# A change to a kernel

A Trainium2 kernel in Tile. Each change is traced through the code before it is run; then its result is given, and at the end why.

## The inputs

From the reference program:

~~~python
kernel_name = 'mk_sandwich_d2_jaxref_r8_be8f3e'
~~~

The reference program's inputs, by name, type and shape:

~~~text
L0_attn_x: float32 [4, 1024, 128]
L0_attn_Wqkv: float32 [384, 128]
L0_attn_Wout: float32 [128, 128]
L0_ffn_w_ln1: float32 [128]
L0_ffn_Wq: float32 [128, 1024]
L0_ffn_Wkva: float32 [128, 48]
L0_ffn_Wkvb: float32 [16, 512]
L0_ffn_Wo: float32 [1024, 128]
L0_ffn_w_ln2: float32 [128]
L0_ffn_Wgate: float32 [128, 8]
L0_ffn_expert_bias: float32 [8]
L0_ffn_Wg: float32 [8, 128, 64]
L0_ffn_Wu: float32 [8, 128, 64]
L0_ffn_Wd: float32 [8, 64, 128]
L0_ffn_sWg: float32 [1, 128, 64]
L0_ffn_sWu: float32 [1, 128, 64]
L0_ffn_sWd: float32 [1, 64, 128]
L1_attn_w_qkv: float32 [128, 384]
L1_ffn_U1: float32 [128, 32]
L1_ffn_V1: float32 [32, 512]
L1_ffn_b1: float32 [512]
L1_ffn_U2: float32 [512, 32]
L1_ffn_V2: float32 [32, 128]
L1_ffn_b2: float32 [128]
~~~

## The kernel

This version passes the check below. Parts that the changes do not touch are left out, as marked.

~~~python
import math
from collections import deque
from contextlib import ExitStack
import concourse.bass as bass
import concourse.tile as tile
from concourse import mybir
from concourse._compat import with_exitstack
from concourse.masks import make_identity
F32 = mybir.dt.float32
AF = mybir.ActivationFunctionType
ALU = mybir.AluOpType
AX = mybir.AxisListType
PSUM = bass.MemoryType.PSUM
P = 128
B, T, D = 4, 1024, 128
NT = T // P
H = 16
NG = 4
DK = 8
EPS = 1e-5
E, I = 8, 64
R = 16
NEG = -1e30
LEAST = -3e38
LIGHT, SPARE, RING = range(3)
class Task:
    def __init__(self, gen, pieces=0):
        self.gen = gen
        self.left = pieces
        self.done = False
        self.kind = None
        self.ready = 0
    def look(self, step=0):
        if self.kind is None and not self.done:
            self.piece(step)
        return self.kind
    def piece(self, step=0):
        before, said = self.kind, next(self.gen, None)
        if before is not None:
            self.left = max(0, self.left - 1)
        if said is None:
            self.done = True
            return
        self.kind, wait = said if isinstance(said, tuple) else (said, 1 if before else 0)
        self.ready = step + wait
    def finish(self):
        while not self.done:
            self.piece()
def free_size(x):
    n = 1
    for d in x.shape[1:]:
        n *= d
    return n
class Metered:
    def __init__(self, engine, name, owed):
        self.engine, self.name, self.owed = engine, name, owed
# ... lines 57 to 60 left out
        def counted(*args, **kw):
            if self.name == "PE":
                moving = args[1] if op == "transpose" else kw["rhs"]
                weights = args[1] if op == "transpose" else kw["lhsT"]
                rows, cols = (-(-n // 32) / 4 for n in (weights.shape[0], free_size(weights)))
                n = 128 if op == "transpose" else 2 * free_size(moving)
                self.owed["PE"] += 0.833 * n * rows * cols
            elif self.name in self.owed:
                n = max(free_size(x) for x in (*args, *kw.values()) if hasattr(x, "shape"))
                self.owed[self.name] += 190 + n * (0.82 if self.name == "ACT" else 0.45 if op == "tensor_scalar" else 1.04)
            return call(*args, **kw)
        return counted
class MeteredCore:
    def __init__(self, nc):
        self.owed = {"PE": 0.0, "ACT": 0.0, "DVE": 0.0}
        self.tensor = Metered(nc.tensor, "PE", self.owed)
        self.scalar = Metered(nc.scalar, "ACT", self.owed)
        self.vector = Metered(nc.vector, "DVE", self.owed)
        self.gpsimd, self.sync = nc.gpsimd, nc.sync
    def pass_step(self):
        gone, self.owed["PE"] = self.owed["PE"], 0.0
        for e in ("ACT", "DVE"):
            self.owed[e] = min(max(0.0, self.owed[e] - gone - 400), 3000.0)
    def behind(self):
        return max(self.owed["ACT"], self.owed["DVE"]) - self.owed["PE"]
@with_exitstack
def sandwich(ctx: ExitStack, tc: tile.TileContext, a: dict, out: bass.AP):
    nc = MeteredCore(tc.nc)
    ET = mybir.EngineType
    ctx.enter_context(tc.manual_schedule(engines={ET.PE, ET.Activation, ET.DVE, ET.Pool, ET.SP}))
    const = ctx.enter_context(tc.tile_pool(name="const", bufs=1))
    pool1 = ctx.enter_context(tc.tile_pool(name="pool1", bufs=1))
    pool2 = ctx.enter_context(tc.tile_pool(name="pool2", bufs=2))
    pool3 = ctx.enter_context(tc.tile_pool(name="pool3", bufs=3))
    pool4 = ctx.enter_context(tc.tile_pool(name="pool4", bufs=4))
    pool6 = ctx.enter_context(tc.tile_pool(name="pool6", bufs=6))
    ps_s = ctx.enter_context(tc.tile_pool(name="ps_s", bufs=3, space=PSUM))
    ps_av = ctx.enter_context(tc.tile_pool(name="ps_av", bufs=1, space=PSUM))
    ps_m = ctx.enter_context(tc.tile_pool(name="ps_m", bufs=1, space=PSUM))
    def ctile(shape, name):
        return const.tile(shape, F32, tag=name, name=name)
    def mtile(name):
        return ps_m.tile([P, 512], F32, tag="m", name=name)
    def rtile(name):
        return ps_s.tile([P, 2, 512], F32, tag="s", name=name)
    xs = []
    for b in range(B):
        xb = ctile([P, NT, D], f"x{b}")
# ... lines 109 to 113 left out
    wqkv_n = pool2.tile([P, 4, D], F32, tag="ta", name="wqkv_n")
# ... lines 115 to 119 left out
    def later(**kw):
        loads.append(kw)
    def load_later(shape, src, name):
        t = ctile(shape, name)
        later(out=t, in_=src)
        return t
    col = lambda v: v.rearrange("(p o) -> p o", o=1)
    stage = pool1.tile([P, 5 * 512], F32, tag="h", name="stage")
# ... lines 128 to 154 left out
    u1, v1 = ctile([P, 2, 32], "u1"), ctile([64, 512], "v1")
# ... lines 156 to 158 left out
    b1 = load_later([P, 4], a["L1_ffn_b1"].rearrange("(f p) -> p f", p=P), "b1")
# ... lines 160 to 174 left out
    minus_half = ctile([P, NT], "minus_half")
# ... lines 176 to 195 left out
    def clear(t):
        nc.gpsimd.memset(t, 0.0)
        nc.gpsimd.tensor_tensor(t[:, 1], t[:, 1], one_row.to_broadcast([P, T]), ALU.add)
    clear(strips[0])
    vs = [ctile([P, NT, H * (DK + 1) + 32 - DK - 1], f"vals{i}") for i in range(2)]
    def by_head(v, t):
        return v[:, t, 0 : H * (DK + 1)].rearrange("p t (h d) -> p t h d", h=H)
    def ones_behind(v):
        nc.gpsimd.memset(v, 0.0)
        for t in range(2):
            nc.gpsimd.memset(by_head(v, slice(4 * t, 4 * t + 4))[:, :, :, DK : DK + 1], 1.0)
    def prepare_weights():
# ... lines 208 to 235 left out
        blocks = pool1.tile([P, NG, 4, R], F32, tag="attT", name="blocks")
# ... lines 237 to 244 left out
        wqn_T = pool1.tile([P, NG, P], F32, tag="y1", name="wqn_T")
        wqn = pool2.tile([P, NG, P], F32, tag="ta", name="wqn")
# ... lines 247 to 278 left out
    def stats(src, mv, ts=range(NT)):
        for i in ts:
            yield LIGHT, 0 if i > ts[0] else 1
            st = pool3.tile([P, 6], F32, tag="st", name="st")
            nc.vector.bn_stats(st, src[:, i, :])
            nc.vector.bn_aggr(mv[:, i, :], st)
    def new_stats():
        return pool4.tile([P, NT, 2], F32, tag="mv", name="mv")
    def inv_root(v, tag="rs", ts=range(NT)):
        rs = pool4.tile([P, NT], F32, tag=tag, name="rs")
        t = slice(ts[0], ts[-1] + 1)
        nc.vector.tensor_scalar(rs[:, t], v[:, t], EPS, None, ALU.add)
        nc.gpsimd.tensor_tensor(rs[:, t], rs[:, t], minus_half[:, t], ALU.pow)
        return rs
    def scaled(dst, src, rs, mean=None, on_act=True, ts=range(NT)):
        for i in ts:
            yield LIGHT, 0 if i > ts[0] else 2
            if i == ts[0] and mean is not None and on_act:
                nb = pool4.tile([P, NT], F32, tag="nb", name="nb")
# ... lines 298 to 304 left out
            else:
                nc.scalar.activation(o, x, AF.Identity, bias=nb[:, i : i + 1], scale=r)
    def normed(dst, src, on_act=True, ts=range(NT)):
        mv = new_stats()
        yield from stats(src, mv, ts)
        rs = inv_root(mv[:, :, 1], ts=ts)
        yield from scaled(dst, src, rs, mv[:, :, 0], on_act, ts)
    def add_normed(b, y, on_act=True):
        yield LIGHT
        t = pool1.tile([P, NT, D], F32, tag="xm", name="ynorm")
        yield from normed(t, y, on_act)
        for c in range(2):
            yield LIGHT
            half = slice(4 * c, 4 * c + 4)
            nc.gpsimd.tensor_tensor(xs[b][:, half], xs[b][:, half], t[:, half], ALU.add)
    def transposed(dst, srcs, weight=None):
        ps = rtile("ps_t")
        for i, src in enumerate(srcs):
            nc.tensor.transpose(ps[:, i // 4, (i % 4) * P : (i % 4 + 1) * P], src, ident)
        flat = ps.rearrange("p c x -> p (c x)")[:, 0 : P * len(srcs)]
        if weight is None:
            nc.scalar.copy(dst, flat)
        else:
            nc.scalar.activation(dst, flat, AF.Copy, scale=weight)
    def tiles(t):
        return [t[:, i, :] for i in range(NT)]
    def new_xT(name, tag="xT"):
        return pool2.tile([P, T], F32, tag=tag, name=name)
    def normed_transposed(b, xT, tag, on_act=True):
        yield LIGHT
        xn = pool1.tile([P, NT, D], F32, tag=tag, name="xn")
        yield from normed(xn, xs[b], on_act)
        yield RING, 1
        transposed(xT, tiles(xn))
    def product(w, xT, name):
        ps = rtile(name)
        n = w.shape[1]
        for c in range(2):
            nc.tensor.matmul(ps[0:n, c, :], lhsT=w, rhs=xT[:, 512 * c : 512 * c + 512], start=True, stop=True)
        return ps[0:n].rearrange("p c x -> p (c x)")
    def project(packed, w, xT, copy):
        yield RING, 1
        t = pool2.tile([P, T], F32, tag=f"packed{len(packed)}", name="packed")
        packed.append(t)
        copy(t, product(w, xT, "ps_p"))
    def spread8(n, packed, g):
        t = strips[n % 3]
        for half, src in enumerate(packed):
            for j in range(4):
                nc.sync.dma_start(
                    out=t[32 * j : 32 * j + DK, half, :], in_=src[32 * g + DK * j : 32 * g + DK * j + DK, :]
                )
        return t
    def values8(v, xT, w, copy):
        yield RING
        ps = rtile("ps_v")
        for i in range(NT):
            nc.tensor.matmul(
                ps[:, i // 4, (i % 4) * P : (i % 4 + 1) * P], lhsT=xT[:, i * P : (i + 1) * P], rhs=w,
                start=True, stop=True,
            )
        copy(
            by_head(v, slice(0, NT))[:, :, :, 0:DK],
            ps.rearrange("p c (t h d) -> p (c t) h d", t=4, h=H),
        )
    def head8(v, kt, h):
        return v[:, kt, (DK + 1) * h : (DK + 1) * h + 32]
    def negated_rows(mx, h, places):
        yield LIGHT
        neg = pool2.tile([P, 4, 4], F32, tag="neg", name="neg")
        nc.vector.tensor_reduce(neg, mx.rearrange("p t a j c -> p t (a j) c"), AX.X, ALU.max, negate=True)
        yield SPARE, 1
        ps = mtile("ps_n")
        nc.tensor.transpose(ps[0:16, 0:P], neg.rearrange("p q j -> p (q j)"), ident)
        nT = pool2.tile([16, P], F32, tag="nT", name="nT")
# ... lines 380 to 386 left out
    def out_projection(attT, w, c, evacuate):
        ps = mtile("ps_o")
        n = w.shape[1]
        for i in range(4):
            tok = slice(i * P, (i + 1) * P)
            for g in range(n):
                nc.tensor.matmul(
                    ps[:, i * P : (i + 1) * P], lhsT=attT[:, g, tok], rhs=w[:, g, :], start=g == 0, stop=g == n - 1
                )
        evacuate(c, ps.rearrange("p (i e) -> p i e", i=4))
    def to_tokens(num, dst, width, ps, n=4):
        for i in range(n):
            nc.tensor.transpose(ps[:, i * P : (i + 1) * P], num[:, i * P : (i + 1) * P], ident)
        ps4 = ps[:, 0 : n * P].rearrange("p (i j r) -> p i j r", i=n, j=4)
        rec = pool2.tile([P, 4, 4], F32, tag="rec3", name="rec3")[:, 0:n]
        nc.vector.reciprocal(rec, ps4[:, :, :, width])
        nc.vector.tensor_tensor(
            dst.rearrange("p i (j d) -> p i j d", j=4), ps4[:, :, :, 0:width],
            rec.unsqueeze(3).to_broadcast([P, n, 4, width]), ALU.mult,
        )
    step_now = [0]
    def strips_free(n):
        return 24 * (n - 2)
    class First:
        width, has_max, scale, pieces = DK, False, float(1.0 / math.sqrt(DK)), (21, 21)
        def __init__(self, b):
            self.b = b
            self.att_free = False
        def begin(self, xn, c):
            cols, ts = slice(512 * c, 512 * c + 512), range(4 * c, 4 * c + 4)
            x, mv = xs[self.b], self.mv
# ... lines 418 to 447 left out
        def take_in(self):
            self.xT = new_xT("xT1")
            self.unit = {}
            if self.b == 0:
                xn = pool1.tile([P, NT, D], F32, tag="xn", name="xn")
                self.packed = [pool2.tile([P, T], F32, tag=f"packed{s}", name="packed") for s in range(2)]
# ... lines 454 to 466 left out
        def prepare(self, g, n):
            yield LIGHT
            if n == 0:
                return
            if n == 1:
                self.second.finish()
            if 0 < n < 3:
                clear(strips[n])
            assert step_now[0] >= strips_free(n)
            self.unit[g] = spread8(n, self.packed, g)
        def rows(self, g, pp, jj):
            t = self.unit[g]
            r = slice(32 * (2 * pp + jj), 32 * (2 * pp + jj) + 32)
            return t[r, 0], t[r, 1]
        def values(self, g, kt, j):
            return head8(self.v, kt, 4 * g + j)
        def clip(self, o):
            nc.vector.tensor_scalar(o, o, float(math.exp(10.0)), float(math.exp(-10.0)), ALU.min, ALU.max)
        def result(self, g, h):
            if g == 0 and h == 0:
                self.att = pool2.tile([P, NT, D], F32, tag="y", name="att1")
            return self.att[:, 4 * h : 4 * h + 4, 32 * g : 32 * g + 32]
        def tail(self):
            b = self.b
            yield RING
            attT = pool1.tile([P, T], F32, tag="attT", name="att1T")
            transposed(attT, tiles(self.att))
            self.att_free = True
            yield RING, 1
            y = pool1.tile([P, NT, D], F32, tag="y1", name="y1")
            ps = rtile("ps_o")
            for i in range(NT):
                nc.tensor.matmul(
                    ps[:, i // 4, (i % 4) * P : (i % 4 + 1) * P], lhsT=attT[:, i * P : (i + 1) * P], rhs=w1[:, 3],
                    start=True, stop=True,
                )
            nc.vector.tensor_copy(y.rearrange("p n e -> p (n e)"), ps.rearrange("p c x -> p (c x)"))
            yield from add_normed(b, y, on_act=False)
    def roped(dst, w, xT):
        n = w.shape[1]
        rb = pool1.tile([P, T], F32, tag="rb", name="rb")
        nc.scalar.copy(rb[0:n], product(w, xT, "pa"))
        for o in range(2):
            nc.sync.dma_start(out=swapped[o:n:2, :], in_=rb[1 - o : n : 2, :])
        nc.vector.tensor_tensor(dst[0:n], rb[0:n], cos[0:n], ALU.mult)
        for c in range(2):
            yield LIGHT, 2 * (1 - c)
            cols = slice(512 * c, 512 * c + 512)
            nc.gpsimd.tensor_tensor(swapped[0:n, cols], swapped[0:n, cols], sin[0:n, cols], ALU.mult)
            nc.gpsimd.tensor_tensor(dst[0:n, cols], dst[0:n, cols], swapped[0:n, cols], ALU.add)
    class Second:
        width, has_max, scale, pieces = R, True, 0.125, (21, 75)
        def __init__(self, b):
            self.b = b
        def take_in(self):
# ... lines 522 to 525 left out
            mv = self.mv = pool3.tile([P, NT, 2], F32, tag="mv2", name="mv2")
            yield from stats(xs[b], mv)
            rs = self.rs = inv_root(mv[:, :, 1], "rs2")
            yield LIGHT, 2
            ms = pool2.tile([P, NT], F32, tag="ms", name="ms")
            nc.vector.tensor_tensor(ms, rs, rs, ALU.mult)
            nc.vector.tensor_tensor(ms, ms, mv[:, :, 1], ALU.mult)
            r2 = inv_root(ms)
            yield LIGHT, 2
            nc.vector.tensor_tensor(r2, r2, rs, ALU.mult)
            xr = pool1.tile([P, NT, D], F32, tag="xn", name="xr")
            yield from scaled(xr, xs[b], r2, mv[:, :, 0])
            yield RING, 1
            self.xT = new_xT("xT2")
            transposed(self.xT, tiles(xr), wln1)
            yield SPARE, 1
            self.v = pool2.tile([P, NT, 32], F32, tag="v2", name="v2l")
            nc.gpsimd.memset(self.v[:, :, R : R + 1], 1.0)
            nc.gpsimd.memset(self.v[:, :, R + 1 : 32], 0.0)
            ps = mtile("ps_v2")
            for kt in range(NT):
                nc.tensor.matmul(
                    ps[:, kt * R : (kt + 1) * R], lhsT=self.xT[:, kt * P : (kt + 1) * P], rhs=wkva[:, 0:R],
                    start=True, stop=True,
                )
            nc.scalar.copy(self.v[:, :, 0:R], ps[:, 0 : NT * R].rearrange("p (t c) -> p t c", t=NT))
        def prepare(self, g, n):
            if g == 0:
                yield RING
                self.kT = pool2.tile([P, T], F32, tag="packed0", name="kT2")
                ps = product(wkl.rearrange("p j r -> p (j r)"), self.xT, "ps_l")
                nc.scalar.activation(self.kT, ps, AF.Identity, bias=one_row2)
                yield RING, 1
                rp = pool2.tile([P, T], F32, tag="packed1", name="rpk")
# ... lines 560 to 563 left out
            if g % 2 == 0:
                yield RING
                lat = self.lat = pool1.tile([P, T], F32, tag="lat", name="lat")
                nc.scalar.copy(lat, product(w2l[:, 4 * g : 4 * g + 8].rearrange("p h r -> p (h r)"), self.xT, "ps_l"))
            yield RING, 1
            rp = pool2.tile([P, T], F32, tag="packed1", name="rp")
# ... lines 570 to 582 left out
        def rows(self, g, pp, jj):
            r = slice(64 * jj, 64 * jj + 64)
            return self.unit[g][r, pp], self.kT[r]
        def values(self, g, kt, j):
            return self.v[:, kt, :]
        def clip(self, o):
            pass
        def negate(self, g, h, mx):
            return negated_rows(mx, h, [self.unit[g][R:P:64, pp] for pp in range(2)])
        def result(self, g, h):
            if g == 0 and h == 0:
                self.att = [pool2.tile([P, 4, H * R], F32, tag="y", name=f"att2{c}") for c in range(2)]
            return self.att[h][:, :, 64 * g : 64 * g + 64]
        def tail(self):
            b = self.b
            yield LIGHT
            x2 = pool1.tile([P, NT, D], F32, tag="y1", name="x2")
            yield from scaled(x2, xs[b], self.rs, self.mv[:, :, 0])
            def residual(c, ps):
                t = slice(4 * c, 4 * c + 4)
                nc.vector.tensor_tensor(x2[:, t, :], ps, x2[:, t, :], ALU.add)
            for c in range(2):
                yield RING
                attT = pool1.tile([P, 2, 512], F32, tag="attT", name="attT2")
# ... lines 607 to 612 left out
                out_projection(attT, w2o, c, residual)
            mv = new_stats()
            yield from stats(x2, mv)
            ms = pool2.tile([P, NT], F32, tag="ms", name="ms")
            nc.vector.tensor_tensor(ms, mv[:, :, 0], mv[:, :, 0], ALU.mult)
            nc.vector.tensor_tensor(ms, ms, mv[:, :, 1], ALU.add)
            rs = inv_root(ms)
            xr = pool1.tile([P, NT, D], F32, tag="xm", name="xr2")
            yield from scaled(xr, x2, rs)
            yield RING, 1
            xT = pool1.tile([P, T], F32, tag="xT4", name="xTe")
# ... lines 624 to 626 left out
            h = pool1.tile([P, 5, 512], F32, tag="h", name="h")
            def gated(h, ps):
                th = pool2.tile([P, 512], F32, tag="ta", name="th")
                nc.scalar.activation(th, ps[:, 0, :], AF.Tanh, scale=0.5)
                sg = pool2.tile([P, 512], F32, tag="tb", name="sg")
                nc.vector.scalar_tensor_tensor(sg, th, 1.0, ps[:, 0, :], ALU.add, ALU.mult)
                nc.vector.tensor_tensor(h, sg, ps[:, 1, :], ALU.mult)
            yield RING, 1
            ps = rtile("pgu")
            for k, w in enumerate((swg, swu)):
                for c in range(2):
                    nc.tensor.matmul(
                        ps[I * c : I * c + I, k, :], lhsT=w, rhs=xT[:, 512 * c : 512 * c + 512], start=True, stop=True,
                        tile_position=(0, I * c),
                    )
            gated(h[:, 4, :], ps)
            for c in range(2):
                for pr in range(4):
                    both = lambda w: w[:, 2 * pr : 2 * pr + 2].rearrange("p e i -> p (e i)")
                    yield RING, 1
                    ps = rtile("pgu")
                    for k, w in enumerate((wg, wu)):
                        nc.tensor.matmul(
                            ps[:, k, :], lhsT=both(w), rhs=xT[:, 512 * c : 512 * c + 512], start=True, stop=True
                        )
                    gated(h[:, pr, :], ps)
                    if pr in (1, 3):
                        yield RING, 1
                        pc = rtile("pc")
                        for k in range(2):
                            r, e = slice(32 * k, 32 * k + E), 2 * (pr - 1 + k)
                            nc.tensor.matmul(
                                pc[:, k, :], lhsT=e_sel[r, e : e + 2].rearrange("p e i -> p (e i)"), rhs=combT[c][r],
                                start=True, stop=True,
                            )
                        nc.vector.tensor_tensor(h[:, pr - 1 : pr + 1, :], h[:, pr - 1 : pr + 1, :], pc, ALU.mult)
                yield SPARE, 1
                py = mtile("py")
                half = slice(I * c, I * c + I)
                toks = [slice(i * P, (i + 1) * P) for i in range(4)]
                for i, tok in enumerate(toks):
                    nc.tensor.matmul(py[:, tok], lhsT=h[half, 4, tok], rhs=swd[half], start=i == 0, stop=False)
                for i, tok in enumerate(toks):
                    for pr in range(4):
                        nc.tensor.matmul(
                            py[:, tok], lhsT=h[:, pr, tok], rhs=wd[:, pr, :], start=False, stop=i == 3 and pr == 3
                        )
                t = slice(4 * c, 4 * c + 4)
                nc.vector.tensor_tensor(
                    x2[:, t, :], py.rearrange("p (i e) -> p i e", i=4), x2[:, t, :], ALU.add
                )
            yield from add_normed(b, x2)
    def gates(xT, combT):
        yield SPARE, 1
        ps = mtile("ps_g")
        for i in range(NT):
            nc.tensor.matmul(
                ps[:, i * E : (i + 1) * E], lhsT=xT[:, i * P : (i + 1) * P], rhs=wgate, start=True, stop=True
            )
        g8 = lambda name: pool1.tile([P, NT, E], F32, tag=name, name=name)
        g1 = lambda name: pool1.tile([P, NT], F32, tag=name, name=name)
        over = lambda t: t.unsqueeze(2).to_broadcast([P, NT, E])
        lg = g8("lg")
        nc.vector.tensor_tensor(
            lg, ps[:, 0 : NT * E].rearrange("p (t e) -> p t e", t=NT),
            ebias.unsqueeze(1).to_broadcast([P, NT, E]), ALU.add,
        )
        yield LIGHT
# ... lines 695 to 700 left out
        tot = g1("tot")
        nc.vector.tensor_reduce(tot, pe, AX.X, ALU.add)
        rtot = g1("rtot")
        nc.vector.reciprocal(rtot, tot)
        pr = g8("pr")
        nc.vector.tensor_tensor(pr, pe, over(rtot), ALU.mult)
        mine = pr.unsqueeze(3).to_broadcast([P, NT, E, E])
        other = pr.unsqueeze(2).to_broadcast([P, NT, E, E])
        gt = pool2.tile([P, NT, E, E], F32, tag="ta", name="gt")
        eq = pool2.tile([P, NT, E, E], F32, tag="tb", name="eq")
        nc.vector.tensor_tensor(gt, other, mine, ALU.is_gt)
        nc.vector.tensor_tensor(eq, other, mine, ALU.is_equal)
        yield LIGHT
        nc.vector.tensor_tensor(eq, eq, tri.unsqueeze(1).to_broadcast([P, NT, E, E]), ALU.mult)
        nc.vector.tensor_tensor(gt, gt, eq, ALU.add)
        rank = g8("rank")
        nc.vector.tensor_reduce(rank, gt, AX.X, ALU.add)
        yield LIGHT
        kept = g8("kept")
        nc.vector.tensor_scalar(kept, rank, 1.5, 0.5, ALU.is_lt, ALU.mult)
        nc.vector.tensor_tensor(kept, kept, pr, ALU.mult)
        two = g1("two")
        nc.vector.tensor_reduce(two, kept, AX.X, ALU.add)
        nc.vector.tensor_scalar(two, two, 2.0, None, ALU.mult)
        rtwo = g1("rtwo")
        nc.vector.reciprocal(rtwo, two)
        comb = pool1.tile([P, NT, 5, E], F32, tag="comb", name="comb")
        nc.vector.tensor_tensor(
            comb, kept.unsqueeze(2).to_broadcast([P, NT, 5, E]),
            rtwo.unsqueeze(2).unsqueeze(3).to_broadcast([P, NT, 5, E]), ALU.mult,
        )
        yield (RING, 1)
        ps = rtile("ps_ct")
        for i in range(NT):
            nc.tensor.transpose(
                ps[0 : 5 * E, i // 4, (i % 4) * P : (i % 4 + 1) * P], comb[:, i].rearrange("p c e -> p (c e)"), ident
            )
        for c in range(2):
            combT.append(pool2.tile([P, 512], F32, tag="pT", name="combT")[0 : 5 * E])
            nc.scalar.copy(combT[c], ps[0 : 5 * E, c, :])
    def low_rank_in(ps, xT):
        n = free_size(xT)
        nc.tensor.matmul(ps[0:64, :], lhsT=u1.rearrange("p k r -> p (k r)"), rhs=xT, start=True, stop=True)
        pT = pool2.tile([P, 512], F32, tag="pT", name="pT")
        nc.scalar.copy(pT[0:64, 0:n], ps[0:64, :])
        return pT
    def low_rank_out(pq, h, f):
        r = slice(32 * f, 32 * f + 32)
        nc.tensor.matmul(pq[r, :], lhsT=u2[:, f, :], rhs=h, start=True, stop=True, tile_position=(0, 32 * f))
    def back_to_features(y, po, qT):
        n = y.shape[1]
        for i in range(n):
            tok = slice(i * P, (i + 1) * P)
            nc.tensor.matmul(po[:, tok], lhsT=qT[:, tok], rhs=v2, start=True, stop=True)
        nc.vector.tensor_tensor(
            y, po.rearrange("p (i e) -> p i e", i=n), b2.unsqueeze(1).to_broadcast([P, n, D]), ALU.add
        )
    class Third:
        width, has_max, scale, pieces = DK, True, float(1.0 / math.sqrt(DK)), (21, 74)
        def __init__(self, b):
            self.b = b
            self.att_free = False
        def take_in(self):
            self.unit = {}
            self.xT = new_xT("xT3")
            yield from normed_transposed(self.b, self.xT, "xn")
            self.packed = []
            for s in range(2):
                yield from project(self.packed, w3[:, s], self.xT, nc.scalar.copy)
            self.v = vs[self.b % 2]
            yield from values8(self.v, self.xT, w3[:, 2], nc.scalar.copy)
        def prepare(self, g, n):
            yield LIGHT
            if n < 2 * B * NG + 3:
                clear(strips[n % 3])
            assert step_now[0] >= strips_free(n)
            t = spread8(n, self.packed, g)
            for j in range(4):
                nc.sync.dma_start(
                    out=t[32 * j + DK : 32 * j + DK + 1, 0].rearrange("o (q c) -> o q c", q=NT),
                    in_=no_max[j : j + 1].unsqueeze(1).to_broadcast([1, NT, P]),
                )
            self.unit[g] = t
        def rows(self, g, pp, jj):
            t = self.unit[g]
            r = slice(32 * (2 * pp + jj), 32 * (2 * pp + jj) + 32)
            return t[r, 0], t[r, 1]
        def values(self, g, kt, j):
            return head8(self.v, kt, 4 * g + j)
        def clip(self, o):
            pass
        def negate(self, g, h, mx):
            return negated_rows(mx, h, [self.unit[g][DK:P:32, 0]])
        def result(self, g, h):
            if g == 0 and h == 0:
                self.y = pool2.tile([P, NT, D], F32, tag="y", name="y3")
            return self.y[:, 4 * h : 4 * h + 4, 32 * g : 32 * g + 32]
        def tail(self):
            b = self.b
            yield from add_normed(b, self.y)
            self.att_free = True
            xT = pool1.tile([P, T], F32, tag="xT4", name="xT4")
            yield from normed_transposed(b, xT, "xm")
            y = pool1.tile([P, NT, D], F32, tag="y1", name="y4")
            for c in range(2):
                yield SPARE, 1
                pT = low_rank_in(mtile("ps_r"), xT[:, 512 * c : 512 * c + 512])
                h4 = None
                for f in range(0, 4, 2):
                    yield RING, 1
                    h4 = h4 or pool1.tile([P, 5, 512], F32, tag="h", name="h4")
                    ph = rtile("ph")
                    kept = []
                    for k in range(2):
                        r = slice(32 * k, 32 * k + 32)
                        w = v1[r, (f + k) * P : (f + k + 1) * P]
                        nc.tensor.matmul(ph[:, k, :], lhsT=w, rhs=pT[r], start=True, stop=True)
                    for k in range(2):
                        xb = pool2.tile([P, 512], F32, tag="ta", name="xb")
                        nc.scalar.activation(xb, ph[:, k, :], AF.Identity, bias=b1[:, f + k : f + k + 1])
                        sq = pool2.tile([P, 512], F32, tag="tb", name="sq")
                        nc.scalar.activation(sq, ph[:, k, :], AF.Square, bias=b1[:, f + k : f + k + 1])
                        nc.gpsimd.tensor_scalar(sq, sq, 0.044715, 1.0, ALU.mult, ALU.add)
                        nc.gpsimd.tensor_tensor(sq, sq, xb, ALU.mult)
                        kept.append((sq, xb))
                    for k, (sq, xb) in enumerate(kept):
                        yield LIGHT, 2 * (1 - k)
                        nc.scalar.activation(sq, sq, AF.Tanh, scale=math.sqrt(2.0 / math.pi))
                        nc.vector.scalar_tensor_tensor(h4[:, f + k], sq, 1.0, xb, ALU.add, ALU.mult)
                yield SPARE, 1
                pq = mtile("pq")
                for f in range(4):
                    low_rank_out(pq, h4[:, f], f)
                qT = pool2.tile([P, 512], F32, tag="pT", name="qT4")
                nc.scalar.copy(qT, pq)
                yield SPARE, 1
                back_to_features(y[:, 4 * c : 4 * c + 4, :], mtile("po"), qT)
            yield from add_normed(b, y)
            nc.sync.dma_start(out=out[b].rearrange("(n p) d -> p n d", p=P), in_=xs[b])
        def quarter(self, num, k):
            def tile(tag, n=T):
                return pool1.tile([P, n], F32, tag=tag, name=tag)
            b, t, w, two = self.b, slice(2 * k, 2 * k + 2), 2 * P, range(2)
            bank = (lambda name: rtile(name)[:, 0, :]) if k == 3 else mtile
            x = xs[b][:, t]
            yield SPARE, 2
            to_tokens(num[:, w * (k % 2) : w * (k % 2) + w], self.y[:, t, D - 32 : D], DK, bank("ps_a"), 2)
            if k == 1:
                work, xb = tile("rb"), pool2.tile([P, T], F32, tag="packed0", name="xb")
                sq = vs[1 - b % 2].rearrange("p t x -> p (t x)")[:, 0:T]
            elif k == 3:
                work, xb, sq = cos, sin, swapped
            else:
                work, xb, sq = (tile(tag) for tag in (("xn", "lat", "attT"), ("xm", "xT4", "y1"))[k // 2])
            xn, y = (work[:, w * i : w * i + w].rearrange("p (i d) -> p i d", i=2) for i in two)
            xT = work[:, 2 * w : 3 * w]
            xb, sq = (v.rearrange("p (f x) -> p f x", f=4) for v in (xb, sq))
            def add_normed_to_x(y):
                yield from normed(y, y, ts=two)
                yield LIGHT
                nc.vector.tensor_tensor(x, x, y, ALU.add)
            yield from add_normed_to_x(self.y[:, t])
            yield from normed(xn, x, ts=two)
            yield RING, 1
            transposed(xT, [xn[:, i, :] for i in two])
            yield SPARE, 1
            pT = low_rank_in(bank("ps_r")[:, 0:w], xT)
            yield RING, 1
            ph = rtile("ph").rearrange("p k (a x) -> p a k x", a=2)
            for f in range(4):
                r = slice(32 * (f % 2), 32 * (f % 2) + 32)
                nc.tensor.matmul(
                    ph[:, f // 2, f % 2], lhsT=v1[r, f * P : f * P + P], rhs=pT[r, 0:w], start=True, stop=True
                )
            for a in two:
                yield LIGHT, 1 - a
                pair = slice(2 * a, 2 * a + 2)
                for f in range(2 * a, 2 * a + 2):
                    nc.scalar.activation(sq[:, f], ph[:, a, f % 2], AF.Square, bias=b1[:, f : f + 1])
                for f in range(2 * a, 2 * a + 2):
                    nc.scalar.activation(xb[:, f], ph[:, a, f % 2], AF.Identity, bias=b1[:, f : f + 1])
                nc.vector.tensor_scalar(sq[:, pair], sq[:, pair], 0.044715, 1.0, ALU.mult, ALU.add)
                nc.vector.tensor_tensor(sq[:, pair], sq[:, pair], xb[:, pair], ALU.mult)
            for a in two:
                yield LIGHT, 1 - a
                pair = slice(2 * a, 2 * a + 2)
                nc.scalar.activation(sq[:, pair], sq[:, pair], AF.Tanh, scale=math.sqrt(2.0 / math.pi))
                nc.vector.scalar_tensor_tensor(xb[:, pair], sq[:, pair], 1.0, xb[:, pair], ALU.add, ALU.mult)
            yield SPARE, 1
            pq = bank("pq")[:, 0:w]
            for f in range(4):
                low_rank_out(pq, xb[:, f], f)
            qT = pool2.tile([P, 512], F32, tag="pT", name="qT4")
            nc.scalar.copy(qT[:, 0:w], pq)
            yield SPARE, 1
            back_to_features(y, bank("po")[:, 0:w], qT)
            yield from add_normed_to_x(y)
            nc.sync.dma_start(out=out[b].rearrange("(n p) d -> p n d", p=P)[:, t], in_=x)
    EASY, LATE = 60, -6
    BEHIND = 1500
    def ahead(u):
        return (58, 53) if u.width == R else (48, 34) if u.has_max else (40, 10)
    layers = [[L(b) for b in range(B)] for L in (First, Second, Third)]
    units = [(layer[b], g) for layer in layers for b in range(B) for g in range(NG)]
    stages = [u for layer in layers for u in layer]
    inputs = [Task(u.take_in(), u.pieces[0]) for u in stages]
    prep = [Task(u.prepare(g, n), (9, 4, 5, 4)[g] if u.width == R else 1) for n, (u, g) in enumerate(units)]
    tails = [None] * len(stages)
    urgent, behind, quarters = deque(), deque(), []
    behind.append((150, Task(prepare_weights(), 12)))
    negated = {}
    def need_tail(k):
        while tails[k] is None or not tails[k].done:
            behind.popleft()[1].finish()
    def need_free(k):
        while not stages[k].att_free:
            behind[0][1].look(step_now[0])
            behind[0][1].piece(step_now[0])
            if behind[0][1].done:
                behind.popleft()
    def need_prep(n):
        for i in range(n + 1):
            if not prep[i].done:
                need_input(i // NG)
                prep[i].finish()
    def need_input(k):
        for i in range(k + 1):
            if not inputs[i].done:
                if i >= B:
                    need_tail(i - B)
                inputs[i].finish()
    def max_tiles(n):
        mx, beside = {}, units[n][0].width != R
        for h in range(2):
            tiles = [(c, qt) for qt in range(4 * h, 4 * h + 4) for c in range(h + 1)]
            if beside:
                tiles.sort(key=lambda t: (t[0], t[1] * (-1 if t[0] == h else 1)))
            for i, (c, qt) in enumerate(tiles):
                for pp in (1, 0) if beside else (0, 1):
                    yield n, h, qt, c, pp, mx, i == len(tiles) - 1 and pp == 1 - beside
    def max_step(n, h, qt, c, pp, mx, last):
        u, g = units[n]
        need_prep(n)
        if h not in mx:
            mx[h] = pool2.tile([P, 4, 2, 2, h + 1], F32, tag=f"mx{h}", name="mx")
        w = min(512, (qt + 1) * P - 512 * c)
        ps = ps_s.tile([P, 2, 512], F32, tag="s", name="ps_q")
        for jj in range(2):
            q, k = u.rows(g, pp, jj)
            nc.tensor.matmul(
                ps[:, jj, 0:w], lhsT=q[:, qt * P : (qt + 1) * P], rhs=k[:, 512 * c : 512 * c + w],
                start=True, stop=True,
            )
        if c == h:
            diag = ps[:, :, w - P : w]
            nc.vector.tensor_tensor(diag, diag, cmask.unsqueeze(1).to_broadcast([P, 2, P]), ALU.add)
        nc.vector.tensor_reduce(mx[h][:, qt - 4 * h, pp, :, c], ps[:, :, 0:w], AX.X, ALU.max)
        if last:
            negated[n, h] = Task(u.negate(g, h, mx[h]))
            urgent.append(negated[n, h])
    def after(task, gen):
        yield LIGHT, 2
        task.finish()
        yield from gen
    def products(n, h, kt, state, pts, q0):
        u, g = units[n]
        last = 4 * h + 3
        if kt == 0:
            state["acc"] = ps_av.tile([P, 512], F32, tag="av", name="av")
# ... lines 970 to 975 left out
        if kt == last:
            num = pool2.tile([P, 512], F32, tag="num", name="num")
            if n == len(units) - 1:
                for i in range(2):
                    half = slice(256 * i, 256 * i + 256)
                    nc.scalar.copy(num[:, half], acc[:, half])
                    quarters.append(Task(u.quarter(num, 2 * h + i), 26))
                return
            nc.scalar.copy(num, acc)
            def back():
                yield SPARE, 2
                to_tokens(num, u.result(g, h), u.width, mtile("ps_a"))
            k = n // NG
            if g == 0 and h == 0 and k > 0:
                if u.width == R or stages[k - 1].width == R:
                    need_free(k - 1)
                elif k > 1:
# ... lines 993 to 997 left out
    def scores(n, h, kt, pps):
        u, g = units[n]
        q0 = max(0, kt * P - 512 * h)
        tiles = [ps_s.tile([P, 2, 512], F32, tag="s", name="ps_k") for pp in pps]
        for pp, ps in zip(pps, tiles):
            for jj in range(2):
                q, k = u.rows(g, pp, jj)
                nc.tensor.matmul(
                    ps[:, jj, q0:512], lhsT=k[:, kt * P : (kt + 1) * P], rhs=q[:, 512 * h + q0 : 512 * h + 512],
                    start=True, stop=True,
                )
        return tiles, q0
    def weigh(n, h, kt, ps, q0):
        u, g = units[n]
        pt = pool6.tile([P, 2, 512], F32, tag="pt", name="pt")
        nc.scalar.activation(pt[:, :, q0:512], ps[:, :, q0:512], AF.Exp, scale=u.scale)
        u.clip(pt[:, :, q0:512])
        if kt >= 4 * h:
            nc.gpsimd.affine_select(
                out=pt[:, :, q0 : q0 + P], in_=pt[:, :, q0 : q0 + P], compare_op=ALU.is_ge, fill=0.0, base=0,
                pattern=[[0, 2], [1, P]], channel_multiplier=-1,
            )
        return pt
    def pick(at, taken):
        step_now[0] = at
        fits = lambda t: t.look(at) not in taken and t.ready <= at and not t.done
        while urgent and urgent[0].done:
            urgent.popleft()
        for t in urgent:
            if not t.done and fits(t):
                return t
        found = []
        i = next((i for i, t in enumerate(prep) if not t.done), None)
        if i is not None and inputs[i // NG].done and at >= 24 * i - ahead(units[i][0])[0]:
            found.append((24 * i - ahead(units[i][0])[1], prep[i]))
        k = next((k for k, t in enumerate(inputs) if not t.done), None)
        if k is not None and at >= 24 * NG * (k - 1) and (k < B or tails[k - B] and tails[k - B].done):
            found.append((24 * NG * k - ahead(stages[k])[0], inputs[k]))
        while behind and behind[0][1].done:
            behind.popleft()
        if behind:
            before, late = 0, math.inf
            for due, t in behind:
                before += t.left if t is not behind[0][1] else 0
                late = min(late, due - 1.6 * before)
            found.append((late, behind[0][1]))
        found += [(24 * len(units), t) for t in quarters if not t.done]
        found = [(due - at - 1.6 * t.left, n, t) for n, (due, t) in enumerate(found) if fits(t)]
        slack, _, t = min(found, default=(math.inf, 0, None))
        return t if slack < EASY and (slack < LATE or nc.behind() < BEHIND) else None
    def other_work(at, light=4):
        taken = set()
        nc.pass_step()
        while t := pick(at, taken):
            if t.kind == LIGHT:
                light -= 1
                if not light:
                    taken.add(LIGHT)
            else:
                taken.add(t.kind)
            t.piece(at)
    maxima = deque(
        (24 * n + i - (26 if units[n][0].width == R else 23), m)
        for n in range(len(units))
        if units[n][0].has_max
        for i, m in enumerate(max_tiles(n))
    )
    waiting = deque()
    def next_products(keep):
        if len(waiting) > keep:
            products(*waiting.popleft())
    at = 0
    for n, (u, g) in enumerate(units):
        need_prep(n)
        for h in range(2):
            if n == 0 and h == 1:
                u.second.finish()
            if u.has_max and not negated[n, h].done:
                negated[n, h].finish()
            state = {}
            for kt in range(4 * h + 4):
                if not u.has_max:
                    (a0, a1), q0 = scores(n, h, kt, (0, 1))
                    pts = [weigh(n, h, kt, ps, q0) for ps in (a0, a1)]
                    next_products(1)
                    for _ in range(2):
                        at += 1
                        if maxima and maxima[0][0] <= at:
                            max_step(*maxima.popleft()[1])
                else:
                    pts = []
                    for pp in range(2):
                        (ps,), q0 = scores(n, h, kt, (pp,))
                        pts.append(weigh(n, h, kt, ps, q0))
                        at += 1
                        if maxima and maxima[0][0] <= at:
                            max_step(*maxima.popleft()[1])
                        if pp == 0 and u.width != R:
                            next_products(0)
                    if u.width == R:
                        next_products(0)
                other_work(at)
                waiting.append((n, h, kt, state, pts, q0))
    while waiting:
        products(*waiting.popleft())
    for t in urgent:
        t.finish()
    while behind:
        behind.popleft()[1].finish()
    while not all(t.done for t in quarters):
        for t in quarters:
            if not t.done:
                t.piece()
_INS = [
    "L0_attn_x", "L0_attn_Wqkv", "L0_attn_Wout", "L0_ffn_w_ln1", "L0_ffn_Wq", "L0_ffn_Wkva", "L0_ffn_Wkvb",
    "L0_ffn_Wo", "L0_ffn_w_ln2", "L0_ffn_Wgate", "L0_ffn_expert_bias", "L0_ffn_Wg", "L0_ffn_Wu", "L0_ffn_Wd",
    "L0_ffn_sWg", "L0_ffn_sWu", "L0_ffn_sWd", "L1_attn_w_qkv", "L1_ffn_U1", "L1_ffn_V1", "L1_ffn_b1",
    "L1_ffn_U2", "L1_ffn_V2", "L1_ffn_b2",
]
def _rope_tables(np):
    freqs = np.float32(1.0) / np.float32(100000.0) ** (np.arange(0, 32, 2, dtype=np.float32) / np.float32(32))
    ang = np.outer(freqs, np.arange(T, dtype=np.float32)).astype(np.float32)
    cos, sin = np.ones((2, 64, T), np.float32), np.zeros((2, 64, T), np.float32)
    for o in range(2):
        cos[:, 32 + o :: 2] = np.cos(ang)
        sin[:, 32 + o :: 2] = np.sin(ang) if o else -np.sin(ang)
    return cos.reshape(P, T), sin.reshape(P, T)
def kernel(**inputs):
    import numpy as np
    import concourse.bacc as bacc
    from concourse.bass_utils import run_bass_kernel_spmd
    nc = bacc.Bacc("TRN2", target_bir_lowering=False, num_devices=1)
    given = {n: np.ascontiguousarray(inputs[n]) for n in _INS}
    given["rope_cos"], given["rope_sin"] = _rope_tables(np)
    arrays, aps = {}, {}
    for name, v in given.items():
        arrays[f"in_{name}_dram"] = v
        aps[name] = nc.dram_tensor(
            f"in_{name}_dram", v.shape, mybir.dt.from_np(v.dtype), kind="ExternalInput"
        ).ap()
    out = nc.dram_tensor("out_0_dram", (B, T, D), F32, kind="ExternalOutput").ap()
# ... lines 1139 to 1143 left out
~~~

## The check

Each version is built for the chip and then run in the instruction-level simulator with its race detector on. The run must end, and the outputs must be finite and agree with the reference within bounds. A version can fail by a data race, a semaphore race, a deadlock, NaN or inf, wrong values, a read of memory that it has not written, or a refusal by the build. The simulator fills memory that was never written with NaN and refuses most reads of bytes that still belong to an earlier tile. Tile gives a tile its slot at its first write; tiles of one tag take their slots in the order in which the code first writes them, while other ready work may be reordered; a deadlock over slots is found when the kernel is built.

## Change 1, to the kernel above

~~~diff
--- before.py
+++ after.py
@@ -738,12 +738,9 @@
         for c in range(2):
             combT.append(pool2.tile([P, 512], F32, tag="pT", name="combT")[0 : 5 * E])
             nc.scalar.copy(combT[c], ps[0 : 5 * E, c, :])
-    def low_rank_in(ps, xT):
-        n = free_size(xT)
+    def low_rank_in(ps, xT, pT):
         nc.tensor.matmul(ps[0:64, :], lhsT=u1.rearrange("p k r -> p (k r)"), rhs=xT, start=True, stop=True)
-        pT = pool2.tile([P, 512], F32, tag="pT", name="pT")
-        nc.scalar.copy(pT[0:64, 0:n], ps[0:64, :])
-        return pT
+        nc.scalar.copy(pT[0:64], ps[0:64, :])
     def low_rank_out(pq, h, f):
         r = slice(32 * f, 32 * f + 32)
         nc.tensor.matmul(pq[r, :], lhsT=u2[:, f, :], rhs=h, start=True, stop=True, tile_position=(0, 32 * f))
@@ -804,7 +801,8 @@
             y = pool1.tile([P, NT, D], F32, tag="y1", name="y4")
             for c in range(2):
                 yield SPARE, 1
-                pT = low_rank_in(mtile("ps_r"), xT[:, 512 * c : 512 * c + 512])
+                pT = pool2.tile([P, 512], F32, tag="pT", name="pT")
+                low_rank_in(mtile("ps_r"), xT[:, 512 * c : 512 * c + 512], pT)
                 h4 = None
                 for f in range(0, 4, 2):
                     yield RING, 1
@@ -853,47 +851,56 @@
             else:
                 work, xb, sq = (tile(tag) for tag in (("xn", "lat", "attT"), ("xm", "xT4", "y1"))[k // 2])
             xn, y = (work[:, w * i : w * i + w].rearrange("p (i d) -> p i d", i=2) for i in two)
-            xT = work[:, 2 * w : 3 * w]
+            xT, pT = (work[:, w * i : w * i + w] for i in (2, 3))
             xb, sq = (v.rearrange("p (f x) -> p f x", f=4) for v in (xb, sq))
+            small = pool1.tile([P, 2, 4], F32, tag=f"small{k}", name="small")
+            mv, rs, nb = small[:, :, 0:2], small[:, :, 2], small[:, :, 3]
+            def normed_own(dst, src):
+                yield from stats(src, mv, two)
+                nc.vector.tensor_scalar(rs, mv[:, :, 1], EPS, None, ALU.add)
+                nc.gpsimd.tensor_tensor(rs, rs, minus_half[:, 0:2], ALU.pow)
+                yield LIGHT, 2
+                nc.vector.scalar_tensor_tensor(nb, mv[:, :, 0], -1.0, rs, ALU.mult, ALU.mult)
+                for i in two:
+                    nc.scalar.activation(
+                        dst[:, i], src[:, i], AF.Identity, bias=nb[:, i : i + 1], scale=rs[:, i : i + 1]
+                    )
             def add_normed_to_x(y):
-                yield from normed(y, y, ts=two)
+                yield from normed_own(y, y)
                 yield LIGHT
                 nc.vector.tensor_tensor(x, x, y, ALU.add)
             yield from add_normed_to_x(self.y[:, t])
-            yield from normed(xn, x, ts=two)
+            yield from normed_own(xn, x)
             yield RING, 1
             transposed(xT, [xn[:, i, :] for i in two])
             yield SPARE, 1
-            pT = low_rank_in(bank("ps_r")[:, 0:w], xT)
+            low_rank_in(bank("ps_r")[:, 0:w], xT, pT)
             yield RING, 1
             ph = rtile("ph").rearrange("p k (a x) -> p a k x", a=2)
             for f in range(4):
                 r = slice(32 * (f % 2), 32 * (f % 2) + 32)
                 nc.tensor.matmul(
-                    ph[:, f // 2, f % 2], lhsT=v1[r, f * P : f * P + P], rhs=pT[r, 0:w], start=True, stop=True
+                    ph[:, f // 2, f % 2], lhsT=v1[r, f * P : f * P + P], rhs=pT[r], start=True, stop=True
                 )
-            for a in two:
-                yield LIGHT, 1 - a
-                pair = slice(2 * a, 2 * a + 2)
-                for f in range(2 * a, 2 * a + 2):
-                    nc.scalar.activation(sq[:, f], ph[:, a, f % 2], AF.Square, bias=b1[:, f : f + 1])
-                for f in range(2 * a, 2 * a + 2):
-                    nc.scalar.activation(xb[:, f], ph[:, a, f % 2], AF.Identity, bias=b1[:, f : f + 1])
-                nc.vector.tensor_scalar(sq[:, pair], sq[:, pair], 0.044715, 1.0, ALU.mult, ALU.add)
-                nc.vector.tensor_tensor(sq[:, pair], sq[:, pair], xb[:, pair], ALU.mult)
-            for a in two:
-                yield LIGHT, 1 - a
-                pair = slice(2 * a, 2 * a + 2)
-                nc.scalar.activation(sq[:, pair], sq[:, pair], AF.Tanh, scale=math.sqrt(2.0 / math.pi))
-                nc.vector.scalar_tensor_tensor(xb[:, pair], sq[:, pair], 1.0, xb[:, pair], ALU.add, ALU.mult)
+            for f in range(4):
+                nc.scalar.activation(sq[:, f], ph[:, f // 2, f % 2], AF.Square, bias=b1[:, f : f + 1])
+                nc.scalar.activation(xb[:, f], ph[:, f // 2, f % 2], AF.Identity, bias=b1[:, f : f + 1])
+            pairs = [slice(2 * a, 2 * a + 2) for a in two]
+            for a in pairs:
+                yield LIGHT, 0 if a.start else 2
+                nc.vector.tensor_scalar(sq[:, a], sq[:, a], 0.044715, 1.0, ALU.mult, ALU.add)
+                nc.vector.tensor_tensor(sq[:, a], sq[:, a], xb[:, a], ALU.mult)
+                nc.scalar.activation(sq[:, a], sq[:, a], AF.Tanh, scale=math.sqrt(2.0 / math.pi))
+            for a in pairs:
+                yield LIGHT, 0 if a.start else 1
+                nc.vector.scalar_tensor_tensor(xb[:, a], sq[:, a], 1.0, xb[:, a], ALU.add, ALU.mult)
             yield SPARE, 1
             pq = bank("pq")[:, 0:w]
             for f in range(4):
                 low_rank_out(pq, xb[:, f], f)
-            qT = pool2.tile([P, 512], F32, tag="pT", name="qT4")
-            nc.scalar.copy(qT[:, 0:w], pq)
+            nc.scalar.copy(xT, pq)
             yield SPARE, 1
-            back_to_features(y, bank("po")[:, 0:w], qT)
+            back_to_features(y, bank("po")[:, 0:w], xT)
             yield from add_normed_to_x(y)
             nc.sync.dma_start(out=out[b].rearrange("(n p) d -> p n d", p=P)[:, t], in_=x)
     EASY, LATE = 60, -6
@@ -1076,7 +1083,7 @@
                 negated[n, h].finish()
             state = {}
             for kt in range(4 * h + 4):
-                if not u.has_max:
+                if not u.has_max or n == len(units) - 1:
                     (a0, a1), q0 = scores(n, h, kt, (0, 1))
                     pts = [weigh(n, h, kt, ps, q0) for ps in (a0, a1)]
                     next_products(1)
@@ -1104,10 +1111,12 @@
         t.finish()
     while behind:
         behind.popleft()[1].finish()
+    passed = [0.0] * 4
     while not all(t.done for t in quarters):
-        for t in quarters:
-            if not t.done:
-                t.piece()
+        k = min((k for k in range(4) if not quarters[k].done), key=lambda k: passed[k])
+        quarters[k].look()
+        passed[k] += 1 if quarters[k].kind != LIGHT else 1 if quarters[k].ready else 1
+        quarters[k].piece()
 _INS = [
     "L0_attn_x", "L0_attn_Wqkv", "L0_attn_Wout", "L0_ffn_w_ln1", "L0_ffn_Wq", "L0_ffn_Wkva", "L0_ffn_Wkvb",
     "L0_ffn_Wo", "L0_ffn_w_ln2", "L0_ffn_Wgate", "L0_ffn_expert_bias", "L0_ffn_Wg", "L0_ffn_Wu", "L0_ffn_Wd",
~~~

### Trace

1. Hunks in order, facts only.
 - `low_rank_in` takes `pT` from its caller, drops `n`, and copies into `pT[0:64]`.
 - Third `tail` allocates the pool2 tag "pT" tile itself, [P, 512].
 - `quarter` gives `pT` columns 768..1024 of `work` and adds a pool1 tile `small{k}` of shape [P, 2, 4]. `normed_own` replaces `normed`.
 - In `quarter` the `ph` reads move into the matmul piece, the GELU pieces are regrouped, and `qT` becomes `xT`.
 - The main loop sends the last unit down the paired-scores branch (tags "s" and "pt").
 - The final drain loop picks a quarter by `passed`.

2. Shapes of `low_rank_in`. In the tail, `ps` is [P, 512], `xT` is a 512-column slice and `pT` is [P, 512], so `pT[0:64]` matches `ps[0:64, :]`. In `quarter`, w = 256: `bank("ps_r")[:, 0:w]`, `xT` and `pT` are all 256 wide. The later `rhs=pT[r]` reads rows 0:32 or 32:64, all written by the copy. Rows 64..127 are never read. Shapes agree in both callers.

3. Does `work` hold four pieces of 256? `tile(tag)` makes [P, T] with T = 1024. The pieces are xn 0..256, y 256..512, xT 512..768 and pT 768..1024. For k = 3 `work` is `cos`, which `roped` multiplies against a [n, T] tile, so it has 1024 columns. `sq` and `xb` are separate tiles. No piece overlaps another.

4. Is `xT` safe as the old `qT`? Its first contents are read by the `low_rank_in` matmul. Then `nc.scalar.copy(xT, pq)` overwrites it, and `pq` depends on `xb`, hence on `ph`, `pT` and that matmul. The write-after-read is also a tracked access to the same tile. `back_to_features(y, ..., xT)` reads tokens 0:128 and 128:256 of it and writes columns 256..512, which are elsewhere. Closed by the data chain.

5. `small`: who writes before each read? `stats(src, mv, two)` runs i = 0 and 1, and `bn_aggr(mv[:, i, :], st)` fills columns 0 and 1 of both rows. `tensor_scalar(rs, mv[:, :, 1], EPS, None, ...)` reads both and writes column 2. The gpsimd `pow` reads `rs` and `minus_half[:, 0:2]`, inside [P, NT]. `scalar_tensor_tensor(nb, mv[:, :, 0], -1.0, rs, mult, mult)` gives -mean*rs in column 3. Identity with scale rs and bias nb gives (x - mean)*rs. Every read byte is written, all operands are fp32 in SBUF, and the pointer operands are [P, 1]. No output byte coincides with an input byte except the in-place pow at equal addresses.

6. Reuse of `small` three times within one quarter: can the second `tensor_scalar` overwrite `rs` before ScalarE has read it? `small` is one tile, and its accesses are ordered by the generated semaphores, including DVE to DVE through `mv`. That ordering matters, because the Trainium skill's Vector engine page says the drain alone does not make a same-engine read-after-write safe. Tags `small0`..`small3` differ per quarter and each is allocated once, so no slot wait exists. Growth is 32 bytes times 4; no space total can be formed.

7. `ph` banks. `ph[:, f // 2, f % 2]` places f = 0, 2 in bank 0 and f = 1, 3 in bank 1. f = 2 starts with its flag set and clears bits of bank 0, but f = 0 is complete and its data stays, as the Trainium skill's PSUM page states (bits, not data). Row tile 0:32 writes only bank 0 and 32:64 only bank 1, so different row tiles do not meet in a bank. The activations follow all four matmuls in code, and same-bank accesses of two engines are serialised. No read happens beside a write.

8. GELU values. Square and Identity are formed for f = 0..3. Per pair, sq becomes (0.044715u²+1)u, then Tanh, then xb = (tanh+1)xb. Pairs are slices 0:2 and 2:4, and `0 if a.start else 2` parses as the wait. The Tanh in the same piece follows the DVE product in code. The arithmetic is what stood before.

9. Last unit in the paired branch: does "pt" (6 buffers) overflow? On entry `waiting` holds 1 entry (2 tiles). Trip 1: 2 new, `next_products(1)` pops nothing, then append makes 2 entries. Trip 2: 4 held plus 2 new equals 6, and then the previous unit's entry is popped. Trip 3: 2 new go into those freed slots, then another pop. The last trip is identical, and the final `while waiting` empties two. Six is the peak.

10. "s" has 3 slots. `scores` takes 2, and `weigh` reads both before anything else allocates. `max_step` and every printed `rtile` are written and read within their own piece; the `ph` of `quarter`, formerly held across yields, no longer is. So at most 2 are live when a third is asked for. A slot cycle does not form.

11. `ps_av` and `num`. The lag keeps the order of `products`, so the previous accumulator's copy precedes the next kt = 0. The previous unit's h = 1 product pops on trip 2, and its `back` is urgent with wait 2, so it runs within a few trips. `num` of (last, 0) appears on trip 6 and that of (last, 1) in the drain after trip 12. With 2 slots both have readers issued beforehand. The middle lines of `products` are left out; the last-unit return is printed after them.

12. `maxima` of the last unit are due by 24n - 23 + 23 = 24n, reached as the previous unit ends. `at` still rises by 2 per trip, and `negated[n, h].finish()` precedes the scores. Quarters 2 and 3 start only after `urgent` and `behind` are finished, so tags "xm", "xT4" and "y1" are free then. Quarters 0 and 1 use "xn", "lat", "attT", "rb", "packed0" and `vs[0]`, which the last stage (b = 3, `vs[1]`) does not read.

13. Drain loop. `quarters` has indices 0..3 (2h + i). `min` runs only while one is unfinished, so it is never empty. `look()` fills a None kind, and `passed` always gains 1, so turns rotate as before. `mtile` results are consumed within each piece, so interleaving with one "m" slot holds. The loop ends when every generator ends.

14. Weighing: no fault was reached. The riskiest new access is the paired scheduling on the last unit together with the reused `xT`. It is closed by `next_products(1)` holding the peak at six "pt" tiles, and by the `pq` data chain. The remaining doubt is the hidden space total and the hidden lines. A pass is expected.

Verdict before the run: it passes the check (chance of passing: 90 in 100).

### Result

The version passed the check. It also gave the right result on a Trainium2 chip.

## Why change 1 passed

A near version deadlocked:

~~~text
DeadlockException: Deadlock detected!
Tile pT_19150 (needed by I-19151, InstTensorCopy from kernel.py::71) is waiting for a slot of tag 'pT' (without tag= or offset=, a tile's tag is its name) of pool 'pool2' (bufs=2); all of that tag's slots are held by qT4_19139, qT4_19146.
Tile po_19156 (needed by I-19157, InstMatmult from kernel.py::71) is waiting for a slot of tag 'm' of pool 'ps_m' (bufs=1); all of that tag's slots are held by ps_r_19148.
If the tiles on a line above must be live at the same time, raise bufs= for their tag or give some of them another tag.
  line 1141, in kernel: with tile.TileContext(nc) as tc:
~~~

From that version to this one (the hunks that bear on the fault; 2 others are left out):

~~~diff
--- before.py
+++ after.py
@@ -739,10 +739,7 @@
             combT.append(pool2.tile([P, 512], F32, tag="pT", name="combT")[0 : 5 * E])
             nc.scalar.copy(combT[c], ps[0 : 5 * E, c, :])
-    def low_rank_in(ps, xT):
-        n = free_size(xT)
+    def low_rank_in(ps, xT, pT):
         nc.tensor.matmul(ps[0:64, :], lhsT=u1.rearrange("p k r -> p (k r)"), rhs=xT, start=True, stop=True)
-        pT = pool2.tile([P, 512], F32, tag="pT", name="pT")
-        nc.scalar.copy(pT[0:64, 0:n], ps[0:64, :])
-        return pT
+        nc.scalar.copy(pT[0:64], ps[0:64, :])
     def low_rank_out(pq, h, f):
         r = slice(32 * f, 32 * f + 32)
@@ -854,16 +852,28 @@
                 work, xb, sq = (tile(tag) for tag in (("xn", "lat", "attT"), ("xm", "xT4", "y1"))[k // 2])
             xn, y = (work[:, w * i : w * i + w].rearrange("p (i d) -> p i d", i=2) for i in two)
-            xT = work[:, 2 * w : 3 * w]
+            xT, pT = (work[:, w * i : w * i + w] for i in (2, 3))
             xb, sq = (v.rearrange("p (f x) -> p f x", f=4) for v in (xb, sq))
+            small = pool1.tile([P, 2, 4], F32, tag=f"small{k}", name="small")
+            mv, rs, nb = small[:, :, 0:2], small[:, :, 2], small[:, :, 3]
+            def normed_own(dst, src):
+                yield from stats(src, mv, two)
+                nc.vector.tensor_scalar(rs, mv[:, :, 1], EPS, None, ALU.add)
+                nc.gpsimd.tensor_tensor(rs, rs, minus_half[:, 0:2], ALU.pow)
+                yield LIGHT, 2
+                nc.vector.scalar_tensor_tensor(nb, mv[:, :, 0], -1.0, rs, ALU.mult, ALU.mult)
+                for i in two:
+                    nc.scalar.activation(
+                        dst[:, i], src[:, i], AF.Identity, bias=nb[:, i : i + 1], scale=rs[:, i : i + 1]
+                    )
             def add_normed_to_x(y):
-                yield from normed(y, y, ts=two)
+                yield from normed_own(y, y)
                 yield LIGHT
                 nc.vector.tensor_tensor(x, x, y, ALU.add)
             yield from add_normed_to_x(self.y[:, t])
-            yield from normed(xn, x, ts=two)
+            yield from normed_own(xn, x)
             yield RING, 1
             transposed(xT, [xn[:, i, :] for i in two])
             yield SPARE, 1
-            pT = low_rank_in(bank("ps_r")[:, 0:w], xT)
+            low_rank_in(bank("ps_r")[:, 0:w], xT, pT)
             yield RING, 1
             ph = rtile("ph").rearrange("p k (a x) -> p a k x", a=2)
@@ -871,28 +881,25 @@
                 r = slice(32 * (f % 2), 32 * (f % 2) + 32)
                 nc.tensor.matmul(
-                    ph[:, f // 2, f % 2], lhsT=v1[r, f * P : f * P + P], rhs=pT[r, 0:w], start=True, stop=True
+                    ph[:, f // 2, f % 2], lhsT=v1[r, f * P : f * P + P], rhs=pT[r], start=True, stop=True
                 )
-            for a in two:
-                yield LIGHT, 1 - a
-                pair = slice(2 * a, 2 * a + 2)
-                for f in range(2 * a, 2 * a + 2):
-                    nc.scalar.activation(sq[:, f], ph[:, a, f % 2], AF.Square, bias=b1[:, f : f + 1])
-                for f in range(2 * a, 2 * a + 2):
-                    nc.scalar.activation(xb[:, f], ph[:, a, f % 2], AF.Identity, bias=b1[:, f : f + 1])
-                nc.vector.tensor_scalar(sq[:, pair], sq[:, pair], 0.044715, 1.0, ALU.mult, ALU.add)
-                nc.vector.tensor_tensor(sq[:, pair], sq[:, pair], xb[:, pair], ALU.mult)
-            for a in two:
-                yield LIGHT, 1 - a
-                pair = slice(2 * a, 2 * a + 2)
-                nc.scalar.activation(sq[:, pair], sq[:, pair], AF.Tanh, scale=math.sqrt(2.0 / math.pi))
-                nc.vector.scalar_tensor_tensor(xb[:, pair], sq[:, pair], 1.0, xb[:, pair], ALU.add, ALU.mult)
+            for f in range(4):
+                nc.scalar.activation(sq[:, f], ph[:, f // 2, f % 2], AF.Square, bias=b1[:, f : f + 1])
+                nc.scalar.activation(xb[:, f], ph[:, f // 2, f % 2], AF.Identity, bias=b1[:, f : f + 1])
+            pairs = [slice(2 * a, 2 * a + 2) for a in two]
+            for a in pairs:
+                yield LIGHT, 0 if a.start else 2
+                nc.vector.tensor_scalar(sq[:, a], sq[:, a], 0.044715, 1.0, ALU.mult, ALU.add)
+                nc.vector.tensor_tensor(sq[:, a], sq[:, a], xb[:, a], ALU.mult)
+                nc.scalar.activation(sq[:, a], sq[:, a], AF.Tanh, scale=math.sqrt(2.0 / math.pi))
+            for a in pairs:
+                yield LIGHT, 0 if a.start else 1
+                nc.vector.scalar_tensor_tensor(xb[:, a], sq[:, a], 1.0, xb[:, a], ALU.add, ALU.mult)
             yield SPARE, 1
             pq = bank("pq")[:, 0:w]
             for f in range(4):
                 low_rank_out(pq, xb[:, f], f)
-            qT = pool2.tile([P, 512], F32, tag="pT", name="qT4")
-            nc.scalar.copy(qT[:, 0:w], pq)
+            nc.scalar.copy(xT, pq)
             yield SPARE, 1
-            back_to_features(y, bank("po")[:, 0:w], qT)
+            back_to_features(y, bank("po")[:, 0:w], xT)
             yield from add_normed_to_x(y)
             nc.sync.dma_start(out=out[b].rearrange("(n p) d -> p n d", p=P)[:, t], in_=x)
@@ -1109,5 +1116,5 @@
         k = min((k for k in range(4) if not quarters[k].done), key=lambda k: passed[k])
         quarters[k].look()
-        passed[k] += 8 if quarters[k].kind != LIGHT else 3 if quarters[k].ready else 1
+        passed[k] += 1 if quarters[k].kind != LIGHT else 1 if quarters[k].ready else 1
         quarters[k].piece()
 _INS = [
~~~

The easiest place to break was the interleaving of the four quarters over the two slots of tag "pT" in `pool2`. In the near version each quarter took two such tiles: `pT` inside `low_rank_in`, and `qT`, written by `nc.scalar.copy(qT[:, 0:w], pq)` and held across `yield SPARE, 1` until `back_to_features` read it.

The message shows `qT4_19139` and `qT4_19146` filling both slots. A later `low_rank_in` holds `ps_r_19148`, the only "m" slot, and waits for `pT_19150`. `po_19156`, whose matmuls likely free one of those `qT4` tiles, waits for that "m" slot. The two waits form the cycle.

Here a quarter takes its `pT` from `work` (`xT, pT = ...`), copies `pq` into `xT`, and asks tag "pT" for nothing. In a quarter an "m" tile is therefore evacuated in the piece that fills it without waiting for a slot of tag "pT"; `to_tokens` still takes a `rec3` tile, which it reads within the same piece. The `passed` weights also differ (8, 3 and 1 against 1 each) and set which quarters meet; either edit alone is not run.

The rule comes from the message: a tile waits while all slots of its tag are held. The kernel before the change kept the shared tag with plain turns over `quarters`; its turn order likely protected it.

The trace in hindsight. The forecast was right. Steps 3, 4 and 13 carry it: four separate pieces of 256 in `work`, the data chain over `xT`, and "m" tiles consumed within a piece. The trace never said that the removed `pT` and `qT` tiles had shared two slots; step 14 instead called the paired scheduling of the last unit and the reused `xT` the riskiest. Step 5 is false in "No output byte coincides with an input byte except the in-place pow": `normed_own(y, y)` also makes the Identity activation write its own source. Its order stays safe, as each element is replaced at its own address. Step 12 is too broad in saying that the last stage does not read the tiles of quarters 0 and 1: `Third.take_in` uses tag "xn" and `spread8` reads the "packed0" tile. Those reads are issued before the quarters begin, so no fault follows. The counts of steps 9, 11 and 12 recount correctly. Step 11 leaned partly on left-out lines of `products`. The result settles the doubt on hidden space.

To carry over. When generators that yield are interleaved by a changed turn order, list for each pool tag the tiles held across a yield and compare their number with `bufs`, including any single PSUM slot held while waiting for one of them.
